# A change to a kernel

A Trainium2 kernel in Tile for eight cores. Each change is traced through the code before it is run; then its result is given, and at the end why.

## The inputs

From the reference program:

~~~python
kernel_name = 'mk_decoder_preln_d1_seqx_r4_e17f54'
~~~

The reference program's inputs, by name, type and shape, before any split over the cores:

~~~text
x: bfloat16 [4, 512, 512]
ctx_2048: bfloat16 [4, 512, 512]
L0_attn_wq: bfloat16 [512, 2048]
L0_attn_wk: bfloat16 [512, 512]
L0_attn_wv: bfloat16 [512, 512]
L0_attn_wo: bfloat16 [2048, 512]
L0_ffn_Wg: bfloat16 [512, 8]
L0_ffn_W1: bfloat16 [8, 512, 704]
L0_ffn_W3: bfloat16 [8, 512, 704]
L0_ffn_W2: bfloat16 [8, 704, 512]
L0_ffn_sw1: bfloat16 [512, 704]
L0_ffn_sw3: bfloat16 [512, 704]
L0_ffn_sw2: bfloat16 [704, 512]
~~~

## The kernel

This version passes the check below.

~~~python
import numpy as np
import ml_dtypes
import concourse.bass as bass
from concourse import mybir
from concourse.masks import make_identity
from concourse.replica_groups import get_cc_xor_peer_info
from concourse.libnrt import logical_to_physical_core_id, get_dma_mask_from_physical, CoreAddress
F32 = mybir.dt.float32
BF = mybir.dt.bfloat16
I32 = mybir.dt.int32
U32 = mybir.dt.uint32
AF = mybir.ActivationFunctionType
ALU = mybir.AluOpType
AX = mybir.AxisListType
POOL = mybir.EngineType.Pool
SPLIT = 2.0 ** 20
SUBN = 1.5 * 2.0 ** 14
GRP = [list(range(8))]
PAIR = [[0, 1], [2, 3], [4, 5], [6, 7]]
MT = [128, 128, 128, 128, 96, 96]
MO = [0, 128, 256, 384, 512, 608]
def input_shard_spec():
    b = ("core_a", "core_b")
    a = ("core_a", "core_b", "hbm")
    return {
        "x": (b, None, None),
        "ctx_2048": (b, None, None),
        "L0_attn_wq": (None, "hbm"),
        "L0_attn_wk": (None, "hbm"),
        "L0_attn_wv": (None, "hbm"),
        "L0_attn_wo": ("hbm", None),
        "L0_ffn_W1": (a, None, None),
        "L0_ffn_W3": (a, None, None),
        "L0_ffn_W2": (a, None, None),
    }
def _rope_table():
    pos = np.arange(512, dtype=np.float32)
    fr = (10000.0 ** (-np.arange(0, 64, 2, dtype=np.float32) / 64)).astype(np.float32)
    th = np.outer(fr, pos).astype(np.float32)
    cs = np.stack([np.cos(th), np.sin(th)], 1)
    return np.tile(cs, (4, 1, 1)).astype(ml_dtypes.bfloat16)
class _InOrder:
    def __init__(self, tc, eng):
        self.tc, self.eng, self.on = tc, eng, False
    def __getattr__(self, name):
        fn = getattr(self.eng, name)
        def call(*a, **k):
            ins = fn(*a, **k)
            return self.tc.keep_in_program_order(ins) if self.on else ins
        return call
def kernel(tc, ins, outs):
    nc = tc.nc
    G, SP = nc.gpsimd, nc.sync
    T, S, V = _InOrder(tc, nc.tensor), _InOrder(tc, nc.scalar), _InOrder(tc, nc.vector)
    pid = nc.partition_id(engines=[mybir.EngineType.DVE])
    par = pid % 2
    with (
        tc.sbuf_pool(name="cst", bufs=1) as cst,
        tc.sbuf_pool(name="big", bufs=1) as big,
        tc.sbuf_pool(name="wrk", bufs=2) as wrk,
        tc.sbuf_pool(name="sml", bufs=4) as sml,
        tc.psum_pool(name="psA", bufs=2) as psA,
        tc.psum_pool(name="psB", bufs=2) as psB,
        tc.psum_pool(name="psC", bufs=2) as psC,
        tc.tile_pool(name="drm", bufs=1, space=bass.MemoryType.DRAM) as drm,
    ):
        xt = big.tile([128, 4, 512], BF, name="xt")
        xsrc = ins["x"][0].rearrange("(n p) d -> p n d", p=128)
        for t in range(4):
            SP.dma_start(out=xt[:, t], in_=xsrc[:, t])
        wk = big.tile([128, 4, 256], BF, name="wk")
        SP.dma_start(out=wk[:], in_=ins["L0_attn_wk"].rearrange("(n p) d -> p n d", p=128))
        cs = cst.tile([128, 2, 512], BF, name="cs")
        SP.dma_start(out=cs[:], in_=nc.inline_tensor(_rope_table(), name="ropetab")[:])
        wq = big.tile([128, 4, 1024], BF, name="wq", tag="wqsel")
        wqs = ins["L0_attn_wq"].rearrange("(n p) d -> p n d", p=128)
        for t in range(4):
            SP.dma_start(out=wq[:, t], in_=wqs[:, t])
        wv = big.tile([128, 4, 256], BF, name="wv")
        SP.dma_start(out=wv[:], in_=ins["L0_attn_wv"].rearrange("(n p) d -> p n d", p=128))
        cx = big.tile([128, 4, 512], BF, name="cx")
        SP.dma_start(out=cx[:], in_=ins["ctx_2048"][0].rearrange("(n p) d -> p n d", p=128))
        wo = big.tile([128, 8, 512], BF, name="wo")
        SP.dma_start(out=wo[:], in_=ins["L0_attn_wo"].rearrange("(n p) d -> p n d", p=128))
        wg = cst.tile([128, 4, 16], BF, name="wg")
        SP.dma_start(out=wg[:, :, 0:8], in_=ins["L0_ffn_Wg"].rearrange("(n p) d -> p n d", p=128))
        def load_ffn(nm, a1, a3, a2):
            w1 = big.tile([128, 4, 704], BF, name=nm + "1")
            SP.dma_start(out=w1[:], in_=a1.rearrange("(n p) d -> p n d", p=128))
            w3 = big.tile([128, 4, 704], BF, name=nm + "3")
            SP.dma_start(out=w3[:], in_=a3.rearrange("(n p) d -> p n d", p=128))
            w2 = big.tile([128, 6, 512], BF, name=nm + "2")
            SP.dma_start(out=w2[:, 0:4], in_=a2[0:512].rearrange("(n p) d -> p n d", p=128))
            SP.dma_start(out=w2[0:96, 4:6], in_=a2[512:704].rearrange("(n p) d -> p n d", p=96))
            return w1, w3, w2
        sw = load_ffn("sw", ins["L0_ffn_sw1"], ins["L0_ffn_sw3"], ins["L0_ffn_sw2"])
        ew = load_ffn("ew", ins["L0_ffn_W1"][0], ins["L0_ffn_W3"][0], ins["L0_ffn_W2"][0])
        ones = cst.tile([128, 512], BF, name="ones")
        V.memset(ones[:], 1.0)
        wrm = psC.tile([128, 512], F32, name="mm")
        for _ in range(17):
            T.matmul(wrm[:], lhsT=ones[:, 0:128], rhs=ones[:], start=True, stop=True)
        ident = cst.tile([128, 128], BF, name="ident")
        make_identity(nc, ident[:])
        vx = big.tile([128, 4, 4, 65], BF, name="vx")
        def rsqrt(y, var, n, eps=1e-5):
            vh = sml.tile([128, n], F32, name="vh%d" % n)
            V.tensor_scalar(vh[:], var, eps, 0.5, ALU.add, ALU.mult)
            V.tensor_scalar(y.bitcast(I32), vh[:].bitcast(I32), -0.5, float(0x5F3759DF - (1 << 22)), ALU.mult, ALU.add)
            for _ in range(2):
                t = sml.tile([128, n], F32, name="nt%d" % n)
                if n == 1:
                    V.scalar_tensor_tensor(t[:], y, vh[:], y, ALU.mult, ALU.mult)
                else:
                    V.tensor_tensor(t[:], y, y, ALU.mult)
                    V.tensor_tensor(t[:], t[:], vh[:], ALU.mult)
                V.scalar_tensor_tensor(y, t[:], 1.5, y, ALU.subtract, ALU.mult)
            return vh
        def ln_stats(src):
            st = sml.tile([128, 6], F32, name="st")
            V.bn_stats(st[:], src)
            mv = sml.tile([128, 2], F32, name="mv")
            V.bn_aggr(mv[:], st[:])
            return mv
        def transpose4(src, dst, both=True):
            tp = psC.tile([128, 4, 128], BF, name="mm")
            for k in range(4):
                T.transpose(tp[:, k], src[:, k * 128:(k + 1) * 128], ident[:])
            if both == "act":
                S.copy(dst, tp[:])
            elif both:
                S.copy(dst[:, 0:2], tp[:, 0:2])
                V.tensor_copy(dst[:, 2:4], tp[:, 2:4])
            else:
                V.tensor_copy(dst, tp[:])
        def e4m3_round(q, d, a, b):
            V.scalar_tensor_tensor(d[:, a:b], q[:, a:b], SPLIT, q[:, a:b], ALU.mult, ALU.subtract)
            V.scalar_tensor_tensor(q[:, a:b], q[:, a:b], SPLIT, d[:, a:b], ALU.mult, ALU.subtract)
            V.tensor_scalar(q[:, a:b], q[:, a:b], SUBN, SUBN, ALU.add, ALU.subtract)
        xnT = big.tile([128, 4, 512], BF, name="xnT", tag="xnh")
        mv4 = cst.tile([128, 4, 2], F32, name="mv4")
        for t in range(4):
            st = sml.tile([128, 6], F32, name="st")
            V.bn_stats(st[:], xt[:, t])
            V.bn_aggr(mv4[:, t], st[:])
        eps = cst.tile([128, 1], F32, name="eps")
        G.memset(eps[:], 1e-5)
        rs4 = cst.tile([128, 4], F32, name="rs4")
        S.activation(rs4[:], mv4[:, :, 1], AF.Sqrt, bias=eps[:])
        V.reciprocal(rs4[:], rs4[:])
        for t in range(4):
            xn = wrk.tile([128, 512], BF, name="xn", bufs=4)
            V.tensor_scalar(xn[:], xt[:, t], mv4[:, t, 0:1], rs4[:, t:t + 1], ALU.subtract, ALU.mult)
            tp = (psC, psB)[t // 2].tile([128, 4, 128], BF, name=("mm", "pv")[t // 2])
            for k in range(4):
                T.transpose(tp[:, k], xn[:, k * 128:(k + 1) * 128], ident[:])
            (S.copy, V.tensor_copy)[t // 2](xnT[:, :, t * 128:(t + 1) * 128], tp[:])
        def proj_rope(lhs, outA, outB):
            ps = psA.tile([128, 2, 512], F32, name="big")
            for hf in range(2):
                for k in range(4):
                    T.matmul(ps[:, hf], lhsT=lhs(k, hf), rhs=xnT[:, k], start=(k == 0), stop=(k == 3))
            ab = wrk.tile([128, 2, 512], BF, name="ab")
            S.copy(ab[:], ps[:])
            c = wrk.tile([128, 2, 512], BF, name="rc")
            s = wrk.tile([128, 2, 512], BF, name="rsn")
            V.tensor_mul(c[:], ab[:], cs[:, 0:1].to_broadcast([128, 2, 512]))
            V.tensor_mul(s[:], ab[:], cs[:, 1:2].to_broadcast([128, 2, 512]))
            V.tensor_sub(outA, c[:, 0], s[:, 1])
            V.tensor_add(outB, c[:, 1], s[:, 0])
        kAB = big.tile([128, 2, 512], BF, name="kAB", tag="kx")
        wkp = big.tile([128, 4, 2, 128], BF, name="wkp")
        wk5 = wk[:].rearrange("p k (g h d) -> p k g h d", g=4, h=2)
        for h in range(2):
            G.tensor_copy(wkp[:, :, h].rearrange("p k (g d) -> p k g d", g=4), wk5[:, :, :, h])
        identf = cst.tile([128, 128], F32, name="identf")
        iot8 = cst.tile([128, 8], F32, name="iot8")
        G.iota(iot8[:], pattern=[[1, 8]], base=0, channel_multiplier=0, allow_small_or_imprecise_dtypes=True)
        own1 = cst.tile([128, 1], F32, name="own1")
        V.tensor_copy(own1[:], iot8[:, bass.ds(par, 1)])
        own0 = cst.tile([128, 1], F32, name="own0")
        V.tensor_scalar(own0[:], own1[:], -1.0, 1.0, ALU.mult, ALU.add)
        V.tensor_copy(identf[:], ident[:])
        V.memset(wg[:, :, 8:9], 1.0 / 512.0)
        ca = cst.tile([128, 16], F32, name="ca")
        V.tensor_reduce(ca[:], cx[:].rearrange("p n (b k) -> p (n b) k", b=4), axis=AX.X, op=ALU.max,
                        apply_absolute_value=True)
        proj_rope(lambda k, hf: wkp[:, k, hf], kAB[:, 0], kAB[:, 1])
        qAB = big.tile([128, 2, 4, 512], BF, name="qAB", tag="qx")
        wqp = big.tile([128, 4, 8, 128], BF, name="wqp", tag="wqx")
        for k in range(4):
            (V.tensor_copy if k == 3 else G.tensor_copy)(
                wqp[:, k].rearrange("p c (g d) -> p c g d", g=4), wq[:, k].rearrange("p (g c d) -> p c g d", g=4, c=8))
        def q_mm(half, jp, ps, parts):
            for jj, hf in parts:
                for k in range(4):
                    T.matmul(ps[:, jj, hf], lhsT=wqp[:, k, 4 * jp + 2 * jj + hf], rhs=xnT[:, k, 256 * half:256 * half + 256],
                             start=(k == 0), stop=(k == 3))
        def q_rope(half, jp, ps):
            tk = slice(256 * half, 256 * half + 256)
            ab = wrk.tile([128, 2, 2, 256], BF, name="ab")
            S.copy(ab[:], ps[:])
            c = wrk.tile([128, 2, 2, 256], BF, name="rc")
            s = wrk.tile([128, 2, 2, 256], BF, name="rsn")
            for z, dst in ((0, c), (1, s)):
                V.tensor_mul(dst[:].rearrange("p j h t -> p (j h) t"), ab[:].rearrange("p j h t -> p (j h) t"),
                             cs[:, z, tk].unsqueeze(1).to_broadcast([128, 4, 256]))
            V.tensor_sub(qAB[:, 0, 2 * jp:2 * jp + 2, tk], c[:, :, 0], s[:, :, 1])
            V.tensor_add(qAB[:, 1, 2 * jp:2 * jp + 2, tk], c[:, :, 1], s[:, :, 0])
        HALVES = ((0, 0), (0, 1), (1, 0), (1, 1))
        T.on = S.on = V.on = True
        for half, jp in ((0, 0), (0, 1), (1, 0)):
            qp = psA.tile([128, 2, 2, 256], F32, name="big")
            q_mm(half, jp, qp, HALVES)
            q_rope(half, jp, qp)
        G.memset(vx[:, :, :, 64:65], 1.0)
        def v_proj(t):
            if True:
                ps = psC.tile([128, 256], F32, name="mm")
                for k in range(4):
                    T.matmul(ps[:], lhsT=xnT[:, k, t * 128:(t + 1) * 128], rhs=wv[:, k], start=(k == 0), stop=(k == 3))
                S.copy(vx[:, t, :, 0:64], ps[:].rearrange("p (g d) -> p g d", g=4))
        pts, ob, oTs = {}, {}, {}
        QI = {1: 0, 3: 1, 0: 2, 2: 3}
        rcs = cst.tile([128, 4, 16], F32, name="rcs")
        KBS = {qb: [qb] + list(range(qb)) for qb in range(4)}
        def scores(qb, kb, gp, warm=0):
            if gp == 0:
                pts[qb, kb] = wrk.tile([128, 4, 4, 128], BF, name="pt", bufs=8)
            sp = psA.tile([128, 2, 512], F32, name="big")
            for _ in range(warm):
                T.matmul(sp[:, 0], lhsT=ones[:, 0:128], rhs=ones[:], start=True, stop=True)
            for hf in range(2):
                for g in (2 * gp, 2 * gp + 1):
                    r = slice(32 * g, 32 * g + 32)
                    T.matmul(sp[:, g % 2], lhsT=kAB[r, hf, kb * 128:(kb + 1) * 128],
                             rhs=qAB[r, hf, :, qb * 128:(qb + 1) * 128], start=(hf == 0), stop=(hf == 1),
                             tile_position=(32 * g, 0))
            sl = pts[qb, kb][:, 2 * gp:2 * gp + 2]
            S.activation(sl.rearrange("p a j q -> p (a j q)"), sp[:].rearrange("p a q -> p (a q)"), AF.Exp, scale=0.125)
            if kb == qb:
                s8 = sl.rearrange("p a j q -> p (a j) q")
                with tc.high_priority():
                    G.affine_select(out=s8, in_=s8, compare_op=ALU.is_ge, fill=0.0, base=0,
                                    pattern=[[0, 8], [1, 128]], channel_multiplier=-1)
        def attn_pv(qb, *gs):
            if 0 in gs:
                ob[qb] = wrk.tile([128, 16, 64], BF, name="o", bufs=2)
            for g in gs:
                pv = psB.tile([128, 4, 65], F32, name="pv")
                for j in range(4):
                    for kb in KBS[qb]:
                        T.matmul(pv[:, j], lhsT=pts[qb, kb][:, g, j], rhs=vx[:, kb, g], start=(kb == qb), stop=(kb == KBS[qb][-1]))
                rc = rcs[:, QI[qb], 4 * g:4 * g + 4]
                V.reciprocal(rc, pv[:, :, 64])
                V.tensor_tensor(ob[qb][:, 4 * g:4 * g + 4], pv[:, :, 0:64], rc.unsqueeze(2).to_broadcast([128, 4, 64]), ALU.mult)
        def attn_tr(qb, *hs, both=False):
            if 0 in hs:
                oTs[qb] = wrk.tile([128, 8, 128], BF, name="oT")
            o2 = ob[qb][:].rearrange("p h d -> p (h d)")
            for h in hs:
                transpose4(o2[:, 512 * h:512 * h + 512], oTs[qb][:, 4 * h:4 * h + 4], both=both)
        wps = {}
        def attn_wo(qb, *cs_):
            if 0 in cs_:
                wps[qb] = psC.tile([128, 512], F32, name="mm")
            for c in cs_:
                T.matmul(wps[qb][:], lhsT=oTs[qb][:, c], rhs=wo[:, c], start=(c == 0), stop=(c == 7))
            if 7 in cs_:
                attn_fin({3: 0, 1: 0, 2: 1, 0: 1}[qb], {3: 0, 2: 0, 1: 1, 0: 1}[qb], wps[qb])
        part = [big.tile([128, 2, 512], BF, name=f"part{i}") for i in range(2)]
        acc = [big.tile([128, 512], F32, name=f"acc{i}") for i in range(2)]
        def attn_fin(i, slot, ps):
            S.copy(part[i][:, slot], ps[:])
            own = (own1, own0)[slot]
            if slot == 1:
                xo = xt[:].rearrange("p a d -> p (a d)")[:, bass.ds((par * 2 + (1 - i)) * 512, 512)]
                V.scalar_tensor_tensor(acc[i][:], ps[:], own[:], xo, ALU.mult, ALU.add)
            else:
                V.scalar_tensor_tensor(acc[i][:], ps[:], own[:], acc[i][:], ALU.mult, ALU.add)
        recvs = [big.tile([128, 512], BF, name=f"recv{i}") for i in range(2)]
        def exchange(i):
            recv = recvs[i]
            with tc.collective(replica_groups=GRP, shared_outs=[recv[:]], sems=1, alternate_barrier_sems=True) as cc:
                (r,) = cc.sems
                for arm in tc.SwitchCoreId([POOL], n=512):
                    p = get_cc_xor_peer_info(arm.logical, 1, node_id_4=arm.node_id_4)
                    cc.remote_dma(recv[:], part[i][:, arm.logical % 2], remote_sem=r, pid=p.peer_pid,
                                  routing_id=p.peer_routing_id, dma_engine_mask=p.peer_dma_mask)
                cc.wait_inc(r, 16, acquire=[recv[:]])
        GMAX = 1e26
        flags = {}
        def guard_flag(i):
            rr = rcs[:, 2 * i:2 * i + 2].rearrange("p a h -> p (a h)")
            cl = sml.tile([128, 32], F32, name="gcl")
            V.tensor_scalar(cl[:], rr, 1.0 / GMAX, GMAX, ALU.max, ALU.min)
            ne = sml.tile([128, 32], BF, name="gne")
            V.tensor_tensor(ne[:], cl[:], rr, ALU.not_equal)
            cn = psB.tile([1, 32], F32, name="pv")
            T.matmul(cn[:], lhsT=ones[:, 0:1], rhs=ne[:], start=True, stop=True)
            fl = sml.tile([1, 1], I32, name="gfl")
            V.tensor_reduce(fl[:], cn[:], axis=AX.X, op=ALU.max)
            flags[i] = fl
        def exact_softmax(i):
            rv = nc.values_load(flags[i][0:1, 0:1], min_val=0, max_val=128)
            on = T.on
            T.on = S.on = V.on = False
            with tc.If(rv != 0):
                for qb in (1 - i, 3 - i):
                    nk = (qb + 1) * 128
                    ob[qb] = wrk.tile([128, 16, 64], BF, name="go", tag="x1")
                    with tc.For_i(0, 4, 1) as j:
                        qj = wrk.tile([128, 2, 128], BF, name="gqj", tag="x1b")
                        V.tensor_copy(qj[:].unsqueeze(2), qAB[:, :, bass.ds(j, 1), qb * 128:(qb + 1) * 128])
                        for g in range(4):
                            r = slice(32 * g, 32 * g + 32)
                            sp = psA.tile([128, 512], F32, name="big")
                            for hf in range(2):
                                T.matmul(sp[:, 0:nk], lhsT=qj[r, hf],
                                         rhs=kAB[r, hf, 0:nk], start=(hf == 0), stop=(hf == 1), tile_position=(32 * g, 0))
                            sc = wrk.tile([128, 512], F32, name="gsc", tag="ab")
                            S.copy(sc[:, 0:nk], sp[:, 0:nk])
                            G.affine_select(out=sc[:, nk - 128:nk], in_=sc[:, nk - 128:nk], compare_op=ALU.is_ge,
                                            fill=-3e38, base=0, pattern=[[-1, 128]], channel_multiplier=1)
                            mx = sml.tile([128, 1], F32, name="gmx")
                            V.tensor_reduce(mx[:], sc[:, 0:nk], axis=AX.X, op=ALU.max)
                            V.tensor_scalar(mx[:], mx[:], -0.125, None, ALU.mult)
                            p = wrk.tile([128, 512], BF, name="gp", tag="rc")
                            S.activation(p[:, 0:nk], sc[:, 0:nk], AF.Exp, bias=mx[:], scale=0.125)
                            tp = psC.tile([128, 4, 128], BF, name="mm")
                            for kb in range(qb + 1):
                                T.transpose(tp[:, kb], p[:, kb * 128:(kb + 1) * 128], ident[:])
                            pT = wrk.tile([128, 4, 128], BF, name="gpT", tag="rsn")
                            V.tensor_copy(pT[:, 0:qb + 1], tp[:, 0:qb + 1])
                            pv = psB.tile([128, 65], F32, name="pv")
                            for kb in range(qb + 1):
                                T.matmul(pv[:], lhsT=pT[:, kb], rhs=vx[:, kb, g], start=(kb == 0), stop=(kb == qb))
                            rc = sml.tile([128, 1], F32, name="grc")
                            V.reciprocal(rc[:], pv[:, 64:65])
                            V.tensor_scalar(ob[qb][:, bass.ds(j + 4 * g, 1)].rearrange("p a d -> p (a d)"), pv[:, 0:64], rc[:], None, ALU.mult)
                    attn_tr(qb, 0, 1)
                    attn_wo(qb, *range(8))
            T.on = S.on = V.on = on
        v_proj(0)
        v_proj(1)
        scores(1, 1, 0)
        qp = psA.tile([128, 2, 2, 256], F32, name="big")
        q_mm(1, 1, qp, HALVES)
        q_rope(1, 1, qp)
        scores(1, 1, 1)
        v_proj(2)
        scores(1, 0, 0)
        v_proj(3)
        scores(1, 0, 1)
        cps = psB.tile([16, 128], F32, name="pv")
        T.transpose(cps[:], ca[:], identf[:])
        cm = cst.tile([16, 1], F32, name="cm")
        V.tensor_reduce(cm[:], cps[:], axis=AX.X, op=ALU.max)
        cmb = cst.tile([16, 128], F32, name="cmb")
        V.tensor_copy(cmb[:], cm[:].to_broadcast([16, 128]))
        scores(3, 3, 0, 1)
        scores(3, 3, 1, 1)
        cps2 = psB.tile([128, 16], F32, name="pv")
        T.matmul(cps2[:], lhsT=cmb[:], rhs=identf[0:16, 0:16], start=True, stop=True)
        cinv = cst.tile([128, 16], F32, name="cinv")
        V.tensor_scalar(cinv[:], cps2[:], 1e-6, 1.0 / 448.0, ALU.max, ALU.mult)
        csc = cst.tile([128, 16], F32, name="csc")
        V.reciprocal(csc[:], cinv[:])
        wT = big.tile([128, 4, 512], BF, name="wT")
        cqa = big.tile([128, 4, 512], F32, name="cqa", tag="wqsel")
        cq, cdq = [], []
        for n in range(4):
            q = cqa[:, n]
            G.tensor_tensor(q.rearrange("p (b k) -> p b k", b=4), cx[:, n].rearrange("p (b k) -> p b k", b=4),
                            csc[:, n * 4:n * 4 + 4].unsqueeze(2).to_broadcast([128, 4, 128]), ALU.mult)
            cq.append(q)
        def ctx_round(n):
            d = wrk.tile([128, 512], F32, name="cd", tag="x1")
            e4m3_round(cq[n], d, 0, 512)
            dq = wrk.tile([128, 512], BF, name="cdq", bufs=4)
            G.tensor_tensor(dq[:].rearrange("p (b k) -> p b k", b=4), cq[n].rearrange("p (b k) -> p b k", b=4),
                            cinv[:, n * 4:n * 4 + 4].unsqueeze(2).to_broadcast([128, 4, 128]), ALU.mult)
            cdq.append(dq)
        attn_pv(1, 0, 1)
        scores(3, 0, 0)
        attn_pv(1, 2, 3)
        scores(3, 0, 1)
        attn_tr(1, 0)
        scores(3, 1, 0)
        attn_tr(1, 1)
        ctx_round(0)
        attn_wo(1, 0, 1)
        scores(3, 1, 1)
        attn_wo(1, 2, 3, 4)
        scores(3, 2, 0)
        ctx_round(1)
        attn_wo(1, 5, 6, 7)
        scores(3, 2, 1)
        scores(0, 0, 0, 1)
        ctx_round(2)
        attn_pv(3, 0)
        scores(0, 0, 1)
        attn_pv(3, 1)
        ctx_round(3)
        scores(2, 2, 0)
        attn_pv(3, 2)
        scores(2, 2, 1)
        attn_pv(3, 3)
        guard_flag(0)
        scores(2, 0, 0)
        attn_tr(3, 0, 1)
        scores(2, 0, 1)
        attn_wo(3, 0, 1, 2, 3)
        scores(2, 1, 0)
        attn_pv(0, 0, 1, 2, 3)
        attn_wo(3, 4, 5, 6, 7)
        scores(2, 1, 1)
        exact_softmax(0)
        exchange(0)
        attn_tr(0, 0, 1, both="act")
        attn_pv(2, 0, 1)
        attn_wo(0, 0, 1, 2, 3)
        attn_pv(2, 2)
        attn_wo(0, 4, 5, 6, 7)
        attn_pv(2, 3)
        guard_flag(1)
        for n in range(4):
            transpose4(cdq[n][:], wT[:, :, n * 128:(n + 1) * 128], both="act")
        gps = psC.tile([128, 4, 16], F32, name="mm")
        for k in range(4):
            for n in range(4):
                T.matmul(gps[:, k, 0:9], lhsT=cdq[n][:, k * 128:(k + 1) * 128], rhs=wg[:, n, 0:9], start=(n == 0), stop=(n == 3))
        gw = cst.tile([128, 4, 16], BF, name="gw")
        V.tensor_copy(gw[:, :, 0:9], gps[:, :, 0:9])
        cwp = psC.tile([128, 8], F32, name="mm")
        for k in range(4):
            T.matmul(cwp[:], lhsT=ones[:, 0:128], rhs=wg[:, k, 0:8], start=(k == 0), stop=(k == 3))
        cw = cst.tile([128, 8], F32, name="cw")
        V.tensor_copy(cw[:], cwp[:])
        attn_tr(2, 0, 1, both=True)
        attn_wo(2, *range(8))
        T.on = S.on = V.on = False
        exact_softmax(1)
        exchange(1)
        ustr = cst.tile([128, 128], BF, name="ustr")
        G.memset(ustr[:], 1.0)
        G.affine_select(out=ustr[:], in_=ustr[:], compare_op=ALU.is_gt, fill=0.0, base=0,
                        pattern=[[1, 128]], channel_multiplier=-1)
        em = cst.tile([128, 8], F32, name="em")
        V.tensor_reduce(em[:], identf[:].rearrange("p (t e) -> p e t", e=8), axis=AX.X, op=ALU.add)
        tpre = cst.tile([128, 16, 8], BF, name="tpre")
        V.tensor_copy(tpre[:], em[:].unsqueeze(1).to_broadcast([128, 16, 8]))
        G.affine_select(out=tpre[:], in_=tpre[:], compare_op=ALU.is_gt, fill=0.0, base=0,
                        pattern=[[8, 16], [0, 8]], channel_multiplier=-1)
        iot = cst.tile([128, 256], BF, name="iot")
        G.iota(iot[:], pattern=[[1, 256]], base=1, channel_multiplier=0, allow_small_or_imprecise_dtypes=True)
        def ffn_up(w1, w3, rhs, hT, cols):
            for m0, m1, w in ((0, 4, 128), (4, 6, 96)):
                n = m1 - m0
                pp = psA.tile([128, 2, 4, 128], F32, name="big")
                for a, ww in enumerate((w1, w3)):
                    for m in range(m0, m1):
                        for k in range(4):
                            T.matmul(pp[0:w, a, m - m0], lhsT=ww[:, k, MO[m]:MO[m] + w], rhs=rhs[:, k, cols],
                                     start=(k == 0), stop=(k == 3))
                th = wrk.tile([128, 4, 128], F32, name="th", tag="ab")
                S.activation(th[0:w, 0:n], pp[0:w, 0, 0:n], AF.Tanh, scale=0.5)
                u = wrk.tile([128, 4, 128], F32, name="sg", tag="rc")
                V.scalar_tensor_tensor(u[0:w, 0:n], th[0:w, 0:n], 1.0, pp[0:w, 0, 0:n], ALU.add, ALU.mult)
                V.scalar_tensor_tensor(hT[0:w, m0:m1, cols], u[0:w, 0:n], 0.5, pp[0:w, 1, 0:n], ALU.mult, ALU.mult)
        def ffn_down(w2, hT, c):
            ps = psC.tile([128, 512], F32, name="mm")
            for m in range(6):
                T.matmul(ps[:], lhsT=hT[0:MT[m], m, c * 128:(c + 1) * 128], rhs=w2[0:MT[m], m], start=(m == 0), stop=(m == 5))
            return ps
        x2 = big.tile([128, 2, 512], F32, name="x2")
        x3 = [big.tile([128, 512], BF, name=f"x3_{i}") for i in range(2)]
        x3T = big.tile([128, 4, 256], BF, name="x3T")
        rs3 = cst.tile([128, 2], F32, name="rs3")
        l8 = cst.tile([128, 2, 8], F32, name="l8")
        m8 = cst.tile([128, 2, 8], F32, name="m8")
        oh = cst.tile([128, 2, 8], BF, name="oh")
        xall = [big.tile([128, 8, 512], BF, name=f"xall{i}", tag=("wqx", "qx")[i]) for i in range(2)]
        ohall = cst.tile([128, 8, 16], BF, name="ohall")
        hS = big.tile([128, 6, 256], BF, name="hS")
        def stage2(i):
            lt = 1 - i
            cols = slice(lt * 128, lt * 128 + 128)
            recv = recvs[i]
            x1 = wrk.tile([128, 512], F32, name="x1")
            V.tensor_tensor(x1[:], acc[i][:], recv[:], ALU.add)
            mv = ln_stats(x1[:])
            xc = wrk.tile([128, 512], F32, name="xc", tag="rsn")
            V.tensor_scalar(xc[:], x1[:], mv[:, 0:1], None, ALU.subtract)
            am = sml.tile([128, 4], F32, name="am")
            V.tensor_reduce(am[:], xc[:].rearrange("p (b k) -> p b k", b=4), axis=AX.X, op=ALU.max,
                            apply_absolute_value=True)
            rs = sml.tile([128, 1], F32, name="rs")
            vh = rsqrt(rs[:], mv[:, 1:2], 1)
            cl = sml.tile([128, 1], F32, name="cl")
            V.tensor_scalar(cl[:], vh[:], rs[:], 2e-4, ALU.mult, ALU.mult)
            ainv = sml.tile([128, 4], F32, name="ainv")
            V.tensor_scalar(ainv[:], am[:], cl[:], 1.0 / 448.0, ALU.max, ALU.mult)
            asc = sml.tile([128, 4], F32, name="asc")
            V.reciprocal(asc[:], ainv[:])
            dsc = sml.tile([128, 4], F32, name="dsc")
            V.tensor_scalar(dsc[:], ainv[:], rs[:], None, ALU.mult)
            d = wrk.tile([128, 512], F32, name="qd", tag="ab")
            dq = wrk.tile([128, 4, 128], BF, name="adq")
            for h in range(2):
                for b in (2 * h, 2 * h + 1):
                    xb = xc[:, b * 128:(b + 1) * 128]
                    V.tensor_scalar(xb, xb, asc[:, b:b + 1], None, ALU.mult)
                e4m3_round(xc, d, 256 * h, 256 * h + 256)
                for b in (2 * h, 2 * h + 1):
                    xb = xc[:, b * 128:(b + 1) * 128]
                    if b < 3:
                        S.activation(dq[:, b], xb, AF.Copy, scale=dsc[:, b:b + 1])
                    else:
                        V.tensor_scalar(dq[:, b], xb, dsc[:, b:b + 1], None, ALU.mult)
            x1b = wrk.tile([128, 512], BF, name="x1b")
            S.copy(x1b[:], x1[:])
            x1T = wrk.tile([128, 4, 128], BF, name="x1T")
            transpose4(x1b[:], x1T[:])
            dT = wrk.tile([128, 4, 128], BF, name="dT")
            transpose4(dq[:].rearrange("p b k -> p (b k)"), dT[:])
            lg = psB.tile([128, 16], F32, name="pv")
            for k in range(4):
                T.matmul(lg[:, 0:9], lhsT=x1T[:, k], rhs=wg[:, k, 0:9], start=(k == 0), stop=False)
            for k in range(4):
                T.matmul(lg[:, 0:9], lhsT=dT[:, k], rhs=gw[:, k, 0:9], start=False, stop=(k == 3))
            ps = psC.tile([128, 512], F32, name="mm")
            for k in range(4):
                T.matmul(ps[:], lhsT=dT[:, k], rhs=wT[:, k], start=(k == 0), stop=(k == 3))
            nm = sml.tile([128, 1], F32, name="nm")
            V.tensor_scalar(nm[:], lg[:, 8:9], -1.0, None, ALU.mult)
            V.scalar_tensor_tensor(l8[:, lt], cw[:], nm[:], lg[:, 0:8], ALU.mult, ALU.add)
            V.max(m8[:, lt], l8[:, lt])
            i8 = sml.tile([128, 8], U32, name="i8")
            V.max_index(i8[:], m8[:, lt], l8[:, lt])
            ixf = sml.tile([128, 1], F32, name="ixf")
            V.tensor_copy(ixf[:], i8[:, 0:1])
            V.tensor_scalar(oh[:, lt], iot8[:], ixf[:], None, ALU.is_equal)
            V.tensor_tensor(x2[:, lt], x1[:], ps[:], ALU.add)
            mv = ln_stats(x2[:, lt])
            rsqrt(rs3[:, lt:lt + 1], mv[:, 1:2], 1)
            V.tensor_scalar(x3[lt][:], x2[:, lt], mv[:, 0:1], rs3[:, lt:lt + 1], ALU.subtract, ALU.mult)
            if i == 1:
                with tc.collective(replica_groups=GRP, shared_outs=[ohall[:]], sems=1, alternate_barrier_sems=True) as cc:
                    (r,) = cc.sems
                    inc = cc.remote_dma_broadcast_einops(ohall[:], oh[:].rearrange("p a e -> p (a e)"), remote_sem=r,
                                                         repeat="R p f -> S p R f")
                    cc.wait_inc(r, inc, acquire=[ohall[:]])
            with tc.collective(replica_groups=GRP, shared_outs=[xall[lt][:]], sems=1, alternate_barrier_sems=True) as cc:
                (r,) = cc.sems
                inc = cc.remote_dma_broadcast_einops(xall[lt][:], x3[lt][:], remote_sem=r, repeat="R p f -> S p R f")
                cc.wait_inc(r, inc, acquire=[xall[lt][:]])
            transpose4(x3[lt][:], x3T[:, :, cols])
        def shared(lt):
            ffn_up(sw[0], sw[1], x3T, hS, slice(lt * 128, lt * 128 + 128))
            ps = ffn_down(sw[2], hS, lt)
            V.tensor_tensor(x2[:, lt], x2[:, lt], ps[:], ALU.add)
        stage2(0)
        shared(1)
        stage2(1)
        shared(0)
        oha = ohall[:].rearrange("p r f -> p (r f)")
        ct = psB.tile([128, 128], F32, name="pv")
        T.matmul(ct[:], lhsT=oha, rhs=ones[:, 0:128], start=True, stop=True)
        cnt = cst.tile([128, 128], BF, name="cnt")
        S.copy(cnt[:], ct[:])
        pos = psB.tile([128, 16, 8], F32, name="pv")
        T.matmul(pos[:].rearrange("p t e -> p (t e)"), lhsT=ustr[:], rhs=oha, start=True, stop=False)
        T.matmul(pos[:].rearrange("p t e -> p (t e)"), lhsT=cnt[:], rhs=tpre[:].rearrange("p t e -> p (t e)"), start=False, stop=True)
        pm = cst.tile([128, 16], F32, name="pm")
        V.scalar_tensor_tensor(pm[:].unsqueeze(1), pos[:].rearrange("p t e -> p e t")[:, bass.ds(pid, 1)], 1.0,
                               ohall[:].rearrange("p r (l e) -> p e (r l)", e=8)[:, bass.ds(pid, 1)], ALU.add, ALU.mult)
        sel = big.tile([128, 16, 256], BF, name="sel", tag="wqsel")
        order = [2 * r + lt for lt in (1, 0) for r in range(8)]
        for n, t in enumerate(order):
            (G.tensor_scalar if n % 3 == 2 else V.tensor_scalar)(sel[:, t], iot[:], pm[:, t:t + 1], None, ALU.is_equal)
        po = cst.tile([128, 2, 8], F32, name="po")
        V.tensor_tensor(po[:].rearrange("p l e -> p (l e)"), pos[:].rearrange("p t e -> p (t e)")[:, bass.ds(pid * 16, 16)],
                        oh[:].rearrange("p l e -> p (l e)"), ALU.mult)
        pn = cst.tile([128, 2], F32, name="pn")
        V.tensor_reduce(pn[:], po[:], axis=AX.X, op=ALU.add)
        ohf = cst.tile([128, 2, 8], F32, name="ohf")
        V.tensor_tensor(ohf[:], oh[:], iot8[:].unsqueeze(1).to_broadcast([128, 2, 8]), ALU.mult)
        en = cst.tile([128, 2], F32, name="en")
        V.tensor_reduce(en[:], ohf[:], axis=AX.X, op=ALU.add)
        kp = cst.tile([128, 2], F32, name="kp")
        V.tensor_scalar(kp[:], pn[:], 256.0, None, ALU.is_lt)
        V.tensor_scalar(pn[:], pn[:], 255.0, None, ALU.min)
        V.scalar_tensor_tensor(pn[:], en[:], 256.0, pn[:], ALU.mult, ALU.add)
        fidx = cst.tile([128, 2], U32, name="fidx")
        V.tensor_copy(fidx[:], pn[:])
        xdT = big.tile([128, 4, 256], BF, name="xdT", tag="kx")
        dp = [psB.tile([128, 2, 256], F32, name="pv") for _ in range(2)]
        for n, (lt, r) in enumerate([(lt, r) for lt in (1, 0) for r in range(8)]):
            for k in range(4):
                T.matmul(dp[k // 2][:, k % 2], lhsT=xall[lt][:, r, k * 128:(k + 1) * 128], rhs=sel[:, 2 * r + lt],
                         start=(n == 0 and k % 2 == 0), stop=(n == 15 and k % 2 == 1))
        S.copy(xdT[:, 0:2], dp[0][:])
        V.tensor_copy(xdT[:, 2:4], dp[1][:])
        hE = big.tile([128, 6, 256], BF, name="hE", tag="xnh")
        oeall = drm.tile([2048, 512], BF, name="oeall")
        oev = oeall[:].rearrange("(r s p) f -> s r p f", r=8, s=2)
        oe = [big.tile([128, 512], BF, name=f"oe{c}") for c in range(2)]
        with tc.collective(replica_groups=GRP, shared_outs=[oeall[:]], sems=1, alternate_barrier_sems=True) as cc:
            (r,) = cc.sems
            inc = 0
            for c in range(2):
                ffn_up(ew[0], ew[1], xdT, hE, slice(c * 128, c * 128 + 128))
                ps = ffn_down(ew[2], hE, c)
                S.copy(oe[c][:], ps[:])
                inc += cc.remote_dma_broadcast_einops(oev[c], oe[c][:], remote_sem=r, repeat="R p f -> S R p f")
            cc.wait_inc(r, inc, acquire=[oeall[:]])
        gk = cst.tile([128, 2], F32, name="gk")
        for lt in range(2):
            nm = sml.tile([128, 1], F32, name="gnm")
            V.scalar_tensor_tensor(nm[:], m8[:, lt, 0:1], -1.0, rs3[:, lt:lt + 1], ALU.mult, ALU.mult)
            e8 = sml.tile([128, 8], F32, name="e8")
            es = sml.tile([128, 1], F32, name="es")
            S.activation(e8[:], l8[:, lt], AF.Exp, bias=nm[:], scale=rs3[:, lt:lt + 1], accum_out=es[:])
            gt_ = sml.tile([128, 1], F32, name="gt_")
            V.reciprocal(gt_[:], es[:])
            V.tensor_tensor(gk[:, lt:lt + 1], gt_[:], kp[:, lt:lt + 1], ALU.mult)
        fin = big.tile([128, 2, 512], BF, name="fin")
        gt = big.tile([128, 2, 512], BF, name="gt")
        for c in range(2):
            G.indirect_dma_start(gt[:, c], None, oeall[:], bass.IndirectOffsetOnAxis(fidx[:, c:c + 1], 0))
            V.scalar_tensor_tensor(fin[:, c], gt[:, c], gk[:, c:c + 1], x2[:, c], ALU.mult, ALU.add)
        with tc.collective(replica_groups=GRP, shared_outs=[xall[0][:], xall[1][:]], sems=1, alternate_barrier_sems=True) as cc:
            (r,) = cc.sems
            inc = 0
            for c in range(2):
                inc += cc.remote_dma_broadcast_einops(xall[c][:], fin[:, c], remote_sem=r, repeat="R p f -> S p R f")
            cc.wait_inc(r, inc, acquire=[xall[0][:], xall[1][:]])
        od = outs[0][:, :, :].rearrange("b (n p) d -> p (b n) d", p=128).rearrange("p (n c) d -> c p n d", c=2)
        for c in range(2):
            for q in range(2):
                (SP, S)[q % 2].dma_start(out=od[c][:, 4 * q:4 * q + 4], in_=xall[c][:, 4 * q:4 * q + 4])
~~~

## The check

Each version is built for the chip and then run in the instruction-level simulator with its race detector on. The run must end, and the outputs must be finite and agree with the reference within bounds. A version can fail by a data race, a semaphore race, a deadlock, NaN or inf, wrong values, a read of memory that it has not written, or a refusal by the build. The simulator fills memory that was never written with NaN and refuses most reads of bytes that still belong to an earlier tile. Tile gives a tile its slot at its first write; tiles of one tag take their slots in the order in which the code first writes them, while other ready work may be reordered; a deadlock over slots is found when the kernel is built.

## Change 1, to the kernel above

~~~diff
--- before.py
+++ after.py
@@ -288,6 +288,112 @@
                     cc.remote_dma(recv[:], part[i][:, arm.logical % 2], remote_sem=r, pid=p.peer_pid,
                                   routing_id=p.peer_routing_id, dma_engine_mask=p.peer_dma_mask)
                 cc.wait_inc(r, 16, acquire=[recv[:]])
+        x2 = big.tile([128, 2, 512], F32, name="x2")
+        x3 = [big.tile([128, 512], BF, name=f"x3_{i}") for i in range(2)]
+        x3T = big.tile([128, 4, 256], BF, name="x3T")
+        rs3 = cst.tile([128, 2], F32, name="rs3")
+        l8 = cst.tile([128, 2, 8], F32, name="l8")
+        m8 = cst.tile([128, 2, 8], F32, name="m8")
+        oh = cst.tile([128, 2, 8], BF, name="oh")
+        xall = [big.tile([128, 8, 512], BF, name=f"xall{i}", tag=("wqx", "qx")[i]) for i in range(2)]
+        ohall = cst.tile([128, 8, 16], BF, name="ohall")
+        hS = big.tile([128, 6, 256], BF, name="hS")
+        s2 = [dict(), dict()]
+        def std_of(var):
+            sd = sml.tile([128, 1], F32, name="sd")
+            S.activation(sd[:], var, AF.Sqrt, bias=eps[:])
+            return sd
+        def s2_x1(i):
+            x1 = wrk.tile([128, 512], F32, name="x1")
+            V.tensor_tensor(x1[:], acc[i][:], recvs[i][:], ALU.add)
+            s2[i]["x1"] = x1
+            s2[i]["mv"] = ln_stats(x1[:])
+        def s2_quant(i):
+            x1, mv = s2[i]["x1"], s2[i]["mv"]
+            sd = std_of(mv[:, 1:2])
+            xc = wrk.tile([128, 512], F32, name="xc", tag="rsn")
+            V.tensor_scalar(xc[:], x1[:], mv[:, 0:1], None, ALU.subtract)
+            x1b = wrk.tile([128, 512], BF, name="x1b")
+            (S.copy, S.copy)[i](x1b[:], x1[:])
+            s2[i]["x1b"] = x1b
+            am = sml.tile([128, 4], F32, name="am")
+            V.tensor_reduce(am[:], xc[:].rearrange("p (b k) -> p b k", b=4), axis=AX.X, op=ALU.max,
+                            apply_absolute_value=True)
+            cl = sml.tile([128, 1], F32, name="cl")
+            V.tensor_scalar(cl[:], sd[:], 1e-4, None, ALU.mult)
+            ainv = sml.tile([128, 4], F32, name="ainv")
+            V.tensor_scalar(ainv[:], am[:], cl[:], 1.0 / 448.0, ALU.max, ALU.mult)
+            asc = sml.tile([128, 4], F32, name="asc")
+            V.reciprocal(asc[:], ainv[:])
+            rs = sml.tile([128, 1], F32, name="rs")
+            V.reciprocal(rs[:], sd[:])
+            d = wrk.tile([128, 512], F32, name="qd", tag="ab")
+            dq = wrk.tile([128, 4, 128], BF, name="adq")
+            dsc = sml.tile([128, 4], F32, name="dsc")
+            for h in range(2):
+                for b in (2 * h, 2 * h + 1):
+                    xb = xc[:, b * 128:(b + 1) * 128]
+                    V.tensor_scalar(xb, xb, asc[:, b:b + 1], None, ALU.mult)
+                e4m3_round(xc, d, 256 * h, 256 * h + 256)
+                if h == 0:
+                    V.tensor_scalar(dsc[:], ainv[:], rs[:], None, ALU.mult)
+                for b in (2 * h, 2 * h + 1):
+                    xb = xc[:, b * 128:(b + 1) * 128]
+                    if b < 3:
+                        S.activation(dq[:, b], xb, AF.Copy, scale=dsc[:, b:b + 1])
+                    else:
+                        V.tensor_scalar(dq[:, b], xb, dsc[:, b:b + 1], None, ALU.mult)
+            s2[i]["dq"] = dq
+        def s2_x1T(i):
+            x1T = wrk.tile([128, 4, 128], BF, name="x1T")
+            transpose4(s2[i]["x1b"][:], x1T[:], both="act")
+            s2[i]["x1T"] = x1T
+        def s2_mm(i):
+            dT = wrk.tile([128, 4, 128], BF, name="dT")
+            transpose4(s2[i]["dq"][:].rearrange("p b k -> p (b k)"), dT[:], both=("act", True)[i])
+            x1T = s2[i]["x1T"]
+            lg = psB.tile([128, 16], F32, name="pv")
+            for k in range(4):
+                T.matmul(lg[:, 0:9], lhsT=x1T[:, k], rhs=wg[:, k, 0:9], start=(k == 0), stop=False)
+            for k in range(4):
+                T.matmul(lg[:, 0:9], lhsT=dT[:, k], rhs=gw[:, k, 0:9], start=False, stop=(k == 3))
+            ps = psC.tile([128, 512], F32, name="mm")
+            for k in range(4):
+                T.matmul(ps[:], lhsT=dT[:, k], rhs=wT[:, k], start=(k == 0), stop=(k == 3))
+            s2[i].update(lg=lg, ps=ps)
+        def s2_gate(i):
+            lt, lg = 1 - i, s2[i]["lg"]
+            nm = sml.tile([128, 1], F32, name="nm")
+            V.tensor_scalar(nm[:], lg[:, 8:9], -1.0, None, ALU.mult)
+            V.scalar_tensor_tensor(l8[:, lt], cw[:], nm[:], lg[:, 0:8], ALU.mult, ALU.add)
+            V.max(m8[:, lt], l8[:, lt])
+            i8 = sml.tile([128, 8], U32, name="i8")
+            V.max_index(i8[:], m8[:, lt], l8[:, lt])
+            ixf = sml.tile([128, 1], F32, name="ixf")
+            V.tensor_copy(ixf[:], i8[:, 0:1])
+            V.tensor_scalar(oh[:, lt], iot8[:], ixf[:], None, ALU.is_equal)
+        def s2_x2(i):
+            lt = 1 - i
+            V.tensor_tensor(x2[:, lt], s2[i]["x1"][:], s2[i]["ps"][:], ALU.add)
+        def s2_x3(i):
+            lt = 1 - i
+            mv = ln_stats(x2[:, lt])
+            sd = std_of(mv[:, 1:2])
+            V.reciprocal(rs3[:, lt:lt + 1], sd[:])
+            V.tensor_scalar(x3[lt][:], x2[:, lt], mv[:, 0:1], rs3[:, lt:lt + 1], ALU.subtract, ALU.mult)
+        def gather_oh():
+            with tc.collective(replica_groups=GRP, shared_outs=[ohall[:]], sems=1, alternate_barrier_sems=True) as cc:
+                (r,) = cc.sems
+                inc = cc.remote_dma_broadcast_einops(ohall[:], oh[:].rearrange("p a e -> p (a e)"), remote_sem=r,
+                                                     repeat="R p f -> S p R f")
+                cc.wait_inc(r, inc, acquire=[ohall[:]])
+        def gather_x3(lt):
+            with tc.collective(replica_groups=GRP, shared_outs=[xall[lt][:]], sems=1, alternate_barrier_sems=True) as cc:
+                (r,) = cc.sems
+                inc = cc.remote_dma_broadcast_einops(xall[lt][:], x3[lt][:], remote_sem=r, repeat="R p f -> S p R f")
+                cc.wait_inc(r, inc, acquire=[xall[lt][:]])
+        def s2_x3T(lt):
+            transpose4(x3[lt][:], x3T[:, :, lt * 128:lt * 128 + 128], both="act")
         GMAX = 1e26
         flags = {}
         def guard_flag(i):
@@ -424,24 +530,43 @@
         attn_wo(0, 4, 5, 6, 7)
         attn_pv(2, 3)
         guard_flag(1)
+        s2_x1(0)
+        s2_quant(0)
         for n in range(4):
             transpose4(cdq[n][:], wT[:, :, n * 128:(n + 1) * 128], both="act")
+        attn_tr(2, 0, 1, both="act")
         gps = psC.tile([128, 4, 16], F32, name="mm")
         for k in range(4):
             for n in range(4):
                 T.matmul(gps[:, k, 0:9], lhsT=cdq[n][:, k * 128:(k + 1) * 128], rhs=wg[:, n, 0:9], start=(n == 0), stop=(n == 3))
         gw = cst.tile([128, 4, 16], BF, name="gw")
-        V.tensor_copy(gw[:, :, 0:9], gps[:, :, 0:9])
-        cwp = psC.tile([128, 8], F32, name="mm")
+        S.copy(gw[:, :, 0:9], gps[:, :, 0:9])
+        attn_wo(2, *range(8))
+        cwp = psB.tile([128, 8], F32, name="pv")
         for k in range(4):
             T.matmul(cwp[:], lhsT=ones[:, 0:128], rhs=wg[:, k, 0:8], start=(k == 0), stop=(k == 3))
         cw = cst.tile([128, 8], F32, name="cw")
         V.tensor_copy(cw[:], cwp[:])
-        attn_tr(2, 0, 1, both=True)
-        attn_wo(2, *range(8))
-        T.on = S.on = V.on = False
         exact_softmax(1)
         exchange(1)
+        s2_x1T(0)
+        s2_mm(0)
+        s2_gate(0)
+        s2_x2(0)
+        s2_x1(1)
+        s2_quant(1)
+        s2_x1T(1)
+        s2_x3(0)
+        gather_x3(1)
+        s2_mm(1)
+        s2_gate(1)
+        gather_oh()
+        s2_x2(1)
+        s2_x3(1)
+        gather_x3(0)
+        s2_x3T(1)
+        s2_x3T(0)
+        T.on = S.on = V.on = False
         ustr = cst.tile([128, 128], BF, name="ustr")
         G.memset(ustr[:], 1.0)
         G.affine_select(out=ustr[:], in_=ustr[:], compare_op=ALU.is_gt, fill=0.0, base=0,
@@ -473,96 +598,11 @@
             for m in range(6):
                 T.matmul(ps[:], lhsT=hT[0:MT[m], m, c * 128:(c + 1) * 128], rhs=w2[0:MT[m], m], start=(m == 0), stop=(m == 5))
             return ps
-        x2 = big.tile([128, 2, 512], F32, name="x2")
-        x3 = [big.tile([128, 512], BF, name=f"x3_{i}") for i in range(2)]
-        x3T = big.tile([128, 4, 256], BF, name="x3T")
-        rs3 = cst.tile([128, 2], F32, name="rs3")
-        l8 = cst.tile([128, 2, 8], F32, name="l8")
-        m8 = cst.tile([128, 2, 8], F32, name="m8")
-        oh = cst.tile([128, 2, 8], BF, name="oh")
-        xall = [big.tile([128, 8, 512], BF, name=f"xall{i}", tag=("wqx", "qx")[i]) for i in range(2)]
-        ohall = cst.tile([128, 8, 16], BF, name="ohall")
-        hS = big.tile([128, 6, 256], BF, name="hS")
-        def stage2(i):
-            lt = 1 - i
-            cols = slice(lt * 128, lt * 128 + 128)
-            recv = recvs[i]
-            x1 = wrk.tile([128, 512], F32, name="x1")
-            V.tensor_tensor(x1[:], acc[i][:], recv[:], ALU.add)
-            mv = ln_stats(x1[:])
-            xc = wrk.tile([128, 512], F32, name="xc", tag="rsn")
-            V.tensor_scalar(xc[:], x1[:], mv[:, 0:1], None, ALU.subtract)
-            am = sml.tile([128, 4], F32, name="am")
-            V.tensor_reduce(am[:], xc[:].rearrange("p (b k) -> p b k", b=4), axis=AX.X, op=ALU.max,
-                            apply_absolute_value=True)
-            rs = sml.tile([128, 1], F32, name="rs")
-            vh = rsqrt(rs[:], mv[:, 1:2], 1)
-            cl = sml.tile([128, 1], F32, name="cl")
-            V.tensor_scalar(cl[:], vh[:], rs[:], 2e-4, ALU.mult, ALU.mult)
-            ainv = sml.tile([128, 4], F32, name="ainv")
-            V.tensor_scalar(ainv[:], am[:], cl[:], 1.0 / 448.0, ALU.max, ALU.mult)
-            asc = sml.tile([128, 4], F32, name="asc")
-            V.reciprocal(asc[:], ainv[:])
-            dsc = sml.tile([128, 4], F32, name="dsc")
-            V.tensor_scalar(dsc[:], ainv[:], rs[:], None, ALU.mult)
-            d = wrk.tile([128, 512], F32, name="qd", tag="ab")
-            dq = wrk.tile([128, 4, 128], BF, name="adq")
-            for h in range(2):
-                for b in (2 * h, 2 * h + 1):
-                    xb = xc[:, b * 128:(b + 1) * 128]
-                    V.tensor_scalar(xb, xb, asc[:, b:b + 1], None, ALU.mult)
-                e4m3_round(xc, d, 256 * h, 256 * h + 256)
-                for b in (2 * h, 2 * h + 1):
-                    xb = xc[:, b * 128:(b + 1) * 128]
-                    if b < 3:
-                        S.activation(dq[:, b], xb, AF.Copy, scale=dsc[:, b:b + 1])
-                    else:
-                        V.tensor_scalar(dq[:, b], xb, dsc[:, b:b + 1], None, ALU.mult)
-            x1b = wrk.tile([128, 512], BF, name="x1b")
-            S.copy(x1b[:], x1[:])
-            x1T = wrk.tile([128, 4, 128], BF, name="x1T")
-            transpose4(x1b[:], x1T[:])
-            dT = wrk.tile([128, 4, 128], BF, name="dT")
-            transpose4(dq[:].rearrange("p b k -> p (b k)"), dT[:])
-            lg = psB.tile([128, 16], F32, name="pv")
-            for k in range(4):
-                T.matmul(lg[:, 0:9], lhsT=x1T[:, k], rhs=wg[:, k, 0:9], start=(k == 0), stop=False)
-            for k in range(4):
-                T.matmul(lg[:, 0:9], lhsT=dT[:, k], rhs=gw[:, k, 0:9], start=False, stop=(k == 3))
-            ps = psC.tile([128, 512], F32, name="mm")
-            for k in range(4):
-                T.matmul(ps[:], lhsT=dT[:, k], rhs=wT[:, k], start=(k == 0), stop=(k == 3))
-            nm = sml.tile([128, 1], F32, name="nm")
-            V.tensor_scalar(nm[:], lg[:, 8:9], -1.0, None, ALU.mult)
-            V.scalar_tensor_tensor(l8[:, lt], cw[:], nm[:], lg[:, 0:8], ALU.mult, ALU.add)
-            V.max(m8[:, lt], l8[:, lt])
-            i8 = sml.tile([128, 8], U32, name="i8")
-            V.max_index(i8[:], m8[:, lt], l8[:, lt])
-            ixf = sml.tile([128, 1], F32, name="ixf")
-            V.tensor_copy(ixf[:], i8[:, 0:1])
-            V.tensor_scalar(oh[:, lt], iot8[:], ixf[:], None, ALU.is_equal)
-            V.tensor_tensor(x2[:, lt], x1[:], ps[:], ALU.add)
-            mv = ln_stats(x2[:, lt])
-            rsqrt(rs3[:, lt:lt + 1], mv[:, 1:2], 1)
-            V.tensor_scalar(x3[lt][:], x2[:, lt], mv[:, 0:1], rs3[:, lt:lt + 1], ALU.subtract, ALU.mult)
-            if i == 1:
-                with tc.collective(replica_groups=GRP, shared_outs=[ohall[:]], sems=1, alternate_barrier_sems=True) as cc:
-                    (r,) = cc.sems
-                    inc = cc.remote_dma_broadcast_einops(ohall[:], oh[:].rearrange("p a e -> p (a e)"), remote_sem=r,
-                                                         repeat="R p f -> S p R f")
-                    cc.wait_inc(r, inc, acquire=[ohall[:]])
-            with tc.collective(replica_groups=GRP, shared_outs=[xall[lt][:]], sems=1, alternate_barrier_sems=True) as cc:
-                (r,) = cc.sems
-                inc = cc.remote_dma_broadcast_einops(xall[lt][:], x3[lt][:], remote_sem=r, repeat="R p f -> S p R f")
-                cc.wait_inc(r, inc, acquire=[xall[lt][:]])
-            transpose4(x3[lt][:], x3T[:, :, cols])
         def shared(lt):
             ffn_up(sw[0], sw[1], x3T, hS, slice(lt * 128, lt * 128 + 128))
             ps = ffn_down(sw[2], hS, lt)
             V.tensor_tensor(x2[:, lt], x2[:, lt], ps[:], ALU.add)
-        stage2(0)
         shared(1)
-        stage2(1)
         shared(0)
         oha = ohall[:].rearrange("p r f -> p (r f)")
         ct = psB.tile([128, 128], F32, name="pv")
~~~

### Trace

1. The diff, in its order.
 - Hunk 1: the `tile()` calls for `x2`, `x3`, `x3T`, `rs3`, `l8`, `m8`, `oh`, `xall` (tags `wqx`, `qx`), `ohall` and `hS` move up. `stage2` becomes `s2_x1`, `s2_quant`, `s2_x1T`, `s2_mm`, `s2_gate`, `s2_x2`, `s2_x3`, `gather_oh`, `gather_x3` and `s2_x3T`. `std_of` adds the `sml` tag `sd`.
 - Hunk 2: `s2_x1(0)` and `s2_quant(0)` now precede `exact_softmax(1)`. `attn_tr(2)` and `attn_wo(2)` move, `gw` is copied by ScalarE, and `cwp` moves from `psC` to `psB`. The rest of stage 2 follows `exchange(1)`, with program order still on.
 - Hunk 3: the old tiles, `stage2` and its two calls go.

2. Early `tile()` for `xall`. Could it take the bytes of `qAB` (tag `qx`) while `exact_softmax(1)` still reads them through `qAB[:, :, bass.ds(j, 1), ...]`? A slot comes at first write. The first write to `xall[1]` is in `gather_x3(1)`, after that block. `xall[0]` replaces `wqp`, last read by `q_mm(1, 1, ...)`, long before. Peers write these buffers remotely, under the same `shared_outs=[xall[lt][:]]` declaration on each core. The collective order is exchange 0, exchange 1, x3(1), oh, x3(0), exactly the old sequence, so the alternating barrier semaphores see the same succession.

3. Tag `x1`, two slots. The first writes are four `cd` tiles, two `go` tiles (qb 1, 3), `x1(0)`, two `go` tiles (qb 0, 2), then `x1(1)`. `x1(0)` now stays live across the `If`, because `s2_x2(0)` reads it afterwards. Does the second `go` wait for ever? `x1(0)` holds slot A and `go(0)` takes B. The readers of `go(0)` are the transposes of `attn_tr(0, 0, 1)`, inside the `If` and ahead of the qb 2 loop. Its release therefore depends only on instructions before the first write of `go(2)`. Slots come from the free pool, so `go(2)` gets B. `x1(1)` gets B after `attn_tr(2, 0, 1)` inside the block, or A after `s2_x2(0)`, which precedes `s2_x1(1)`. There is no cycle.

4. Tag `x1b`, two slots: `x1b(0)` is written in `s2_quant(0)` and read in `s2_x1T(0)`, after the `If`. That leaves one slot for `gqj`. Each `For_i(0, 4, 1)` body has one `gqj`, and all its readers are matmuls of the same trip. One slot suffices for trips 0, 1 and 3 of both loops, at the cost of overlap.

5. Tags `ab` and `rsn`: `qd(0)` and `xc(0)` have their last readers within `s2_quant(0)`, for `xc(0)` the `S.activation(dq[:, b], ...)` calls and the last `V.tensor_scalar`. They are free before `gsc` and `gpT`. `adq`, `x1T` and `dT` have no users inside the `If`. `oT` has `oTs[2]`, consumed by `attn_wo(2)` before the `If`, so both slots can serve there.

6. In-order waits on VectorE. `s2_x1(0)` reads `recvs[0]`, filled by the peer through `exchange(0)`. Does the peer's send need something behind its own `s2_x1(0)`? `part[0]` comes from `attn_fin` for qb 1 and qb 3, both earlier, and `exact_softmax(0)` precedes the exchange. `s2_x1(1)` reads `recvs[1]`; the peer's `part[1]` comes from qb 0 and qb 2, through `attn_wo(2)` and the `If`, both ahead of that read. Neither direction loops.

7. PSUM `mm`, two banks, along the new order: four `wT` transposes, two `attn_tr(2)` transposes, `gps`, `wps[2]`. ScalarE evacuates them in the same order, through `transpose4(..., both="act")`, `S.copy(gw...)` and `attn_fin`'s `S.copy`; VectorE also reads `wps[2]`. After the `If`: `tp` for `x1T(0)`=A, `tp` for `dT(0)`=B, `ps(0)`=A, `tp` for `x1T(1)`=B. `tp` for `dT(1)` needs A, freed by `s2_x2(0)`. That read is on VectorE ahead of everything that waits on `dT(1)`, so it can complete. `ps(1)` takes B once `x1T(1)` is copied.

8. PSUM `pv`: after the guard's `cn`, `cwp` takes a bank and `V.tensor_copy(cw[:], cwp[:])` frees it before the `If`. `lg(0)` is read in `s2_gate(0)`, `lg(1)` in `s2_gate(1)`. The Trainium skill says a first matmul clears written bits over its whole bank in the quadrants written; `lg` and `ps` are separate tiles in different banks, and each `gps` column group finishes before the next starts, so no open sum is lost.

9. Operands. `std_of` runs `S.activation(sd[:], var, AF.Sqrt, bias=eps[:])`, with `var` an SBUF [128,1] slice and `eps` filled by `G.memset(eps[:], 1e-5)` long before. `S.copy(gw...)` reads PSUM and writes bf16 SBUF, which ScalarE may do. `sd` has four buffers and four uses; `vh1` and `nt1` vanish, so space does not grow.

10. Values. The old clamp was `vh * rs * 2e-4` with `vh = 0.5*(var+eps)`, that is 1e-4·sqrt(var+eps). The new one is `sd * 1e-4`: equal. `rs = 1/sd` is written before `dsc` uses it; `dsc` is formed at h=0 after rounding, and its first reader follows. The skill gives sqrt a measured maximum of 58 ULP over [1,2), around 7e-6 relative, tiny beside bf16 rounding. `asc` depends on `sd` only through the clamp.

11. Readers before writers? `wT`, `gw` and `cw` are all written before `s2_mm(0)`. `oh[:, 1]` comes from gate 0 and `oh[:, 0]` from gate 1, both ahead of `gather_oh()`. `x3T` has both halves before `shared(1)`. `s2_x3` reads `x2` before `shared` adds to it, so `x3` stays the pre-FFN norm. `acc[1]` is rebuilt in the `If` by slot 1, then slot 0, before `s2_x1(1)`.

12. Program order across the `If`: `exact_softmax` saves `on`, clears the flags and restores them. This is the path call 0 already took, and the later kept instructions depend only on earlier ones. The internals of `keep_in_program_order` are not printed; nothing shown conflicts.

13. Weighing. No fault survived. The riskiest new access is the second `go` write, made while `x1(0)` keeps one of two slots. It is closed by `attn_tr(qb, 0, 1)` inside the same block, which ends the first `go`. A slot deadlock there remains the leading risk. The forecast is a pass.

Verdict before the run: it passes the check (chance of passing: 83 in 100).

### Result

The version deadlocked.

~~~text
concourse.bass_interp.DeadlockException: Deadlock detected!
Tile gqj_1859 (needed by I-1845, BassTileConditionalBlock from kernel.py::414) is waiting for a slot of tag 'x1b' of pool 'wrk' (bufs=2); only 1 of that tag's slots is held (by x1b_1727), but this control-flow block can't start until as many are free as its body uses.
If the tiles on a line above must be live at the same time, raise bufs= for their tag or give some of them another tag.
Core 0, ins I-2118, BassTileSwitchBlock from kernel.py::286 deadlocked waiting for instruction I-2114, InstTensorCopy from kernel.py::48 to complete in instruction I-2118
Core 0, ins I-2118, BassTileSwitchBlock from kernel.py::286 deadlocked waiting for instruction I-1971, InstTensorCopy from kernel.py::48 to complete in instruction I-2118
Core 0, ins I-2631, InstRemoteWaitInc from kernel.py::290 deadlocked waiting for instruction I-2231, InstRemoteDMAHostgenTriggerAnt from kernel.py::288 to start in instruction I-2631
Core 0, ins I-2631, InstRemoteWaitInc from kernel.py::290 deadlocked waiting for instruction I-2508, InstRemoteDMAHostgenTriggerAnt from kernel.py::288 to start in instruction I-2631
~~~

## Trying a fix

The message says the conditional block needing `gqj_1859` cannot start until tag `x1b` has as many free slots as its body uses; `x1b_1727` holds one of two. The body writes `gqj` in two loops, one per `qb`, so it likely asks for both slots. Change 1 writes `x1b(0)` in `s2_quant(0)` before `exact_softmax(1)`, while its reader `s2_x1T(0)` stands after it. Step 4's count of one slot per trip does not apply. The same slip sits on tag `x1`: `x1(0)` lives until `s2_x2(0)`, and the body writes two `go` tiles. This repair keeps both live tiles off the body's tags. `pt` (eight slots of 4 KiB) and `xn` (four of 1 KiB) are absent from the body and idle by then, so retagging costs no space.

~~~diff
--- before.py
+++ after.py
@@ -305,5 +305,5 @@
             return sd
         def s2_x1(i):
-            x1 = wrk.tile([128, 512], F32, name="x1")
+            x1 = wrk.tile([128, 512], F32, name="x1", tag="pt", bufs=8)
             V.tensor_tensor(x1[:], acc[i][:], recvs[i][:], ALU.add)
             s2[i]["x1"] = x1
@@ -314,5 +314,5 @@
             xc = wrk.tile([128, 512], F32, name="xc", tag="rsn")
             V.tensor_scalar(xc[:], x1[:], mv[:, 0:1], None, ALU.subtract)
-            x1b = wrk.tile([128, 512], BF, name="x1b")
+            x1b = wrk.tile([128, 512], BF, name="x1b", tag="xn", bufs=4)
             (S.copy, S.copy)[i](x1b[:], x1[:])
             s2[i]["x1b"] = x1b
~~~

Tags `x1` and `x1b` then hold only `cd`, `go` and `gqj`, all free when the second block starts. All ten `pt` tiles are first written before `x1(0)`; those of `qb` 3 have been read by then, and the four `xn` tiles ended at the first transposes. Slot counts stay as they were and no slot grows, so the space total does not grow. What remains is a fault in the later interleaved stage 2 that the deadlock hid. Chance of passing: 84 in 100.

The patched version passed the check.

The run confirms that the deadlock is gone and that no later fault shows in the check; the patched version was not run on a chip. The patch cures the fault and gives up no part of the change, as both tiles only move to slots idle by then. The two hunks ran together, so the need for the `x1` one is not proven. Raising `bufs` to 3 on both tags is another place to mend, for 3 KiB more per partition; it was not run.

## Why change 1 failed

Tile schedules an `If` as one discrete unit, so a tile held across it is freed only beyond the block, and reuse in turn inside the body cannot help it to start. The message reports one of the two `x1b` slots held and the block still unable to start, so the body's two `gqj` tiles count as two slots.

In the passing kernel `stage2(0)` followed `exact_softmax(1)`. No tile of tag `x1` or `x1b` was then written before the block and read after it, and both slots of each were free.

On a chip. The build stops while the instructions are being ordered, so no program exists and nothing reaches a chip.

The trace in hindsight. Step 4 is the error: "One slot suffices for trips 0, 1 and 3 of both loops, at the cost of overlap." It assumed that slots are taken one after another inside the block. It also left out trip 2 of the loop's four. Step 3 makes the same assumption for `x1`: "`go(2)` gets B", justified by releases within the body. Both tested reuse inside the block and never asked what must be free before the block can start.

Step 12 holds for the order flags, but its likeness to call 0 does not extend to slots: call 0 met free tags and call 1 did not. Step 13 named the right kind of risk, a slot deadlock, but at `go` where the message names `gqj`, and closed it with `attn_tr(qb, 0, 1)`, which acts only after the block has begun.

The patched version leaves the body as it was and takes the two tiles that span it off the body's tags.

To carry over. When work is moved ahead of a Tile `If`, list each tile written before the block, not used in it and still used after it, and add, per tag, the slots that the block's body uses: both for the two `gqj` here, and never more than `bufs`, since the eight `gsc` tiles of tag `ab` share two slots in the passing kernel. If the sum exceeds `bufs` while the listed tiles are held, the block cannot start, even where the body could reuse one slot in turn.
